# A change to a kernel

A Trainium2 kernel in raw Bass. Each change is traced through the code before it is run; then its result is given, and at the end why.

## The inputs

From the reference program:

~~~python
kernel_name = 'mk_cond_resid_d4_seqx_r8_8d15ba'
~~~

The reference program's inputs, by name, type and shape:

~~~text
x: float32 [128, 32, 128]
cond_1024: float32 [128, 128]
L0_cond_W_f: float32 [128, 128]
L0_cond_b_f: float32 [128]
L0_cond_W_i: float32 [128, 128]
L0_cond_b_i: float32 [128]
L0_cond_W_h: float32 [128, 128]
L0_cond_b_h: float32 [128]
L1_cond_W_router: float32 [8, 256]
L1_cond_router_bias: float32 [8]
L1_cond_s_w1: float32 [2, 256, 128]
L1_cond_s_w3: float32 [2, 256, 128]
L1_cond_s_w2: float32 [2, 128, 256]
L1_cond_r_w1: float32 [8, 128, 128]
L1_cond_r_w2: float32 [8, 128, 128]
L2_cond_weight: float32 [128, 128]
L3_cond_base_layer: float32 [128, 128]
L3_cond_w1: float32 [128, 128]
L3_cond_b1: float32 [128]
L3_cond_w2: float32 [128, 2048]
L3_cond_b2: float32 [2048]
L3_cond_ln_g: float32 [128]
L3_cond_ln_b: float32 [128]
~~~

## The kernel

This version passes the check below. Parts that the changes do not touch are left out, as marked.

~~~python
from contextlib import ExitStack
import concourse.bass as bass
from concourse import mybir
F32 = mybir.dt.float32
F32R = mybir.dt.float32r
ALU = mybir.AluOpType
ACT = mybir.ActivationFunctionType
AX_X = mybir.AxisListType.X
P = 128
B, S = 128, 32
N = B * S
NE, NS = 8, 4
RANK = 8
EPS = 1e-8
LN_EPS = 1e-5
GATE_EPS = 1e-9
BIG = 1e30
BANK = 512
TILES = ((0, 512), (512, 1024), (1536, 1024), (2560, 1024), (3584, 512))
NT = len(TILES)
T = 1024
TB = T // S
PAD = S + 1
NK = NS + NE
LAG = 3
NTT = N // P
GP = B // 16
V_BF, V_BI, V_BH, V_LNG, V_LNB, V_B1, V_B2 = 0, 1, 2, 3, 4, 5, 6
V_COLS = V_B2 + 2 * RANK
UP, SIDE, XUP, XDOWN, DOWN = 0, NS, 2 * NS, 2 * NS + NE, 2 * NS + 2 * NE
SPLIT_BLOCKS = 2 * NS + NE
SPLIT = (6, 7, 8, 9, 10)
W1C = (3 * NS + 2 * NE) * P
GATES_AT, MOD_AT, RANK_AT, LAST_AT = 2, 5, 7, 9
H_AT, XA_AT, XB_AT, XBT_AT = 3, 5, 6, 8
USES = ["f0", "i0", "c0", "f1", "i1", "ae", "logits0"]
for _t in range(NT):
    for _k in range(NK):
        if _k == GATES_AT:
            USES.append(f"gates{_t}")
        USES.append(f"z{_t}.{_k}")
        if _k < NS:
            USES.append(f"g{_t}.{_k}")
        if _k == 0 and _t + 1 < NT:
            USES.append(f"c{_t + 1}")
        if _t == 0:
            USES += {H_AT: ["h"], XA_AT: ["xa"], XB_AT: ["xb"], XBT_AT: ["xbT"]}.get(_k, [])
        else:
            USES += {MOD_AT: [f"mod{_t - 1}"], RANK_AT: [f"rank{_t - 1}"], LAST_AT: [f"last{_t - 1}"]}.get(_k, [])
    if _t + 1 < NT:
        USES.append(f"logits{_t + 1}")
    if _t + 2 < NT:
        USES += [f"f{_t + 2}", f"i{_t + 2}"]
USES += [f"mod{NT - 1}", f"rank{NT - 1}", f"last{NT - 1}"]
PAIRS = 3
PLACE = {name: (i % PAIRS, i // PAIRS) for i, name in enumerate(USES)}
def build(nc, xT, w0, w1, w2, w3, cond, condT, wr, vec, rbias, outT, gates_dram):
    with ExitStack() as ctx:
        def sb(name, shape, dt=F32):
            return ctx.enter_context(nc.sbuf_tensor(name, shape, dt))
        def sem(name):
            return ctx.enter_context(nc.semaphore(name))
        X = sb("X", [P, N])
        xs_hi = [sb(f"xs_hi{i}", [P, T], F32R) for i in range(2)]
        xs_lo = [sb(f"xs_lo{i}", [P, T], F32R) for i in range(2)]
        w1_hi = sb("w1_hi", [P, SPLIT_BLOCKS * P], F32R)
        w1_lo = sb("w1_lo", [P, SPLIT_BLOCKS * P], F32R)
        wd_sb = sb("wd_sb", [P, NK * P])
# ... lines 69 to 72 left out
        x0_lo = sb("x0_lo", [P, T], F32R)
        w0_hi = sb("w0_hi", [P, 3 * P], F32R)
        w0_lo = sb("w0_lo", [P, 3 * P], F32R)
        wd_hi = sb("wd_hi", [P, len(SPLIT) * P], F32R)
# ... lines 77 to 85 left out
        post = sb("post", [P, 3 * T])
        w0_sb = sb("w0_sb", [P, 3 * P])
        w2_sb = sb("w2_sb", [P, 2 * P])
        w3_sb = sb("w3_sb", [P, P + 2 * P * RANK])
        XA = sb("XA", [P, T])
        XBT = sb("XBT", [P, T])
# ... lines 92 to 101 left out
        BT = P // S
# ... lines 103 to 120 left out
        XB = um
        gate_rows = [g_rows[:, e, :] for e in range(6)] + [w3_sb[:, P + i * T:P + (i + 1) * T] for i in range(2)]
        assert B * RANK == T and SPLIT_BLOCKS * P <= 2 * T
        class Layer0:
            def __init__(self, t):
                n = TILES[t][1]
                self.nb, self.n, self.pn = n // S, n, n // S * PAD
                if t == 0:
                    rows = g_rows[:, :, :].rearrange("p a b -> p (a b)")
                    self.F, self.C = rows[:, 0:n], rows[:, n:2 * n]
                    self.G, self.Sum, self.fp, self.seeds = (rows[:, i * T:i * T + self.pn] for i in range(1, 5))
                else:
                    self.F, self.C = Fb[:, 0:n], Cb[:, 0:n]
                    self.G, self.Sum, self.fp, self.seeds = (b[:, 0:self.pn] for b in (Gb, Sb, fp, seeds))
                self.ones, self.mask = ones_R[:, 0:self.pn], mask_H[:, 0:n]
            def steps(self, padded):
                return padded.rearrange("p (b s) -> p b s", s=PAD)[:, :, 1:PAD]
        layer0 = [Layer0(t) for t in range(NT)]
        class Route:
            def __init__(self, t):
                nt = TILES[t][1] // P
                self.nt, self.w = nt, nt * NE
                self.S, self.SEL, self.OH1, self.OH2, self.TMP = (
                    route[:, i, 0:nt * NE].rearrange("p (t e) -> p t e", e=NE) for i in range(5))
                self.flat_S = route[:, 0, 0:nt * NE]
                self.by_e = route[:, 5, 0:nt * NE]
                self.out = self.by_e.rearrange("p (e t) -> p t e", e=NE)
                self.red = red[:, :, 0:nt]
        routes = [Route(t) for t in range(NT)]
        pair = [ctx.enter_context(nc.psum_tensor(f"pair{i}", [P, T], F32)) for i in range(PAIRS)]
        acc = ctx.enter_context(nc.psum_tensor("acc", [P, T], F32))
# ... lines 152 to 177 left out
        w0_rounded, w0_split, wd_rounded, wd_split = (
            sem("w0_rounded"), sem("w0_split"), sem("wd_rounded"), sem("wd_split"))
# ... lines 180 to 184 left out
        END = NT - 1
        END_N = TILES[END][1]
        END_PIECES = [(h, slice(h * END_N // 2, (h + 1) * END_N // 2)) for h in range(2)]
        def at(h):
            return slice(h * BANK, h * BANK + END_N // 2)
        def tile(buf, t):
            c0, n = TILES[t]
            return buf[:, c0:c0 + n]
        def by_batch(ap):
            return ap.rearrange("p (b s) -> p b s", s=S)
        def per_batch(tab, c0, n):
            return tab[:, c0 // S:(c0 + n) // S].unsqueeze(2).to_broadcast([P, n // S, S])
        def w1_of(i):
            return w1_hi[:, i * P:(i + 1) * P], w1_lo[:, i * P:(i + 1) * P]
        def w1_third(i):
            return slice(i * NE * P, (i + 1) * NE * P)
        def wait_filled(eng, name):
            s, n = PLACE[name]
            eng.wait_ge(filled[s], n + 1)
            return pair[s], drained[s]
        def wait_drained(eng, name):
            s, n = PLACE[name]
            eng.wait_ge(drained[s], n + 1)
        def take_pair(pe, name):
            s, n = PLACE[name]
            if n > 0:
                pe.wait_ge(drained[s], n)
            return pair[s], filled[s]
        def split_count(t, k):
            return (t - 1) * len(SPLIT) + SPLIT.index(k) + 1
        def split_before(t, k):
            c = split_count(t, k) - LAG - 1
            return (c // len(SPLIT) + 1, SPLIT[c % len(SPLIT)]) if c >= 0 else None
        block = ctx.enter_context(nc.Block())
        @block.sync
        def _(sp):
            sp.dma_start(w0_sb[:, :], w0).then_inc(w0_in, 16)
            sp.dma_start(condT_sb[:, :], condT).then_inc(small_in, 16)
            sp.dma_start(wr_sb[:, :], wr).then_inc(small_in, 16)
# ... lines 224 to 232 left out
            for t in range(NT):
                c0, n = TILES[t]
                at = gates_dram[NE * c0:NE * (c0 + n)]
                wait_drained(sp, f"gates{t}")
                sp.dma_start(at.rearrange("(r c) -> r c", c=P), gates_T[0:routes[t].w, :]).then_inc(gates_out, 16)
                sp.wait_ge(gates_out, 16 * (t + 1))
# ... lines 239 to 248 left out
            for h, c in END_PIECES:
                sp.wait_ge(end_y, h + 1)
                sp.dma_start(tile(outT, END)[:, c], y[:, c]).then_inc(y_out, 16)
            sp.wait_ge(y_out, 16 * (NT + 1))
        @block.gpsimd
        def _(pool):
# ... lines 255 to 268 left out
            def seed(t):
                l, b0 = layer0[t], TILES[t][0] // S
                nc.gpsimd.tensor_copy(l.seeds.rearrange("p (b s) -> p b s", s=PAD)[:, :, 0:1],
                                      condT_sb[:, b0:b0 + l.nb].unsqueeze(2)).then_inc(seeded, 1)
# ... lines 273 to 292 left out
            nc.gpsimd.affine_select(out=own[:, :, :], in_=own[:, :, :], compare_op=ALU.is_ge, fill=0.0,
                                    base=RANK - 1, pattern=[[RANK, 16], [0, S]],
                                    channel_multiplier=-1).then_inc(own_ready, 1)
            for t in range(2, NT):
                pool.wait_ge(init_scan, t)
                seed(t)
        @block.scalar
        def _(a):
            a.dma_start(tile(X, 0), tile(xT, 0)).then_inc(x_in[0], 16)
            a.dma_start(vec_sb[:, :], vec).then_inc(vec_in, 16)
            a.preload_act_table_set("sigmoid_and_others")
            a.wait_ge(vec_in, 16)
            a.wait_ge(const_step, 2)
            def gates(t):
                l = layer0[t]
                if t >= 2:
                    a.wait_ge(x1_ready, t)
                ps, read = wait_filled(a, f"f{t}")
                nc.scalar.activation(l.F, ps[:, 0:l.n], ACT.Sigmoid, bias=vec_sb[:, V_BF:V_BF + 1]).then_inc(read, 1)
                ps, read = wait_filled(a, f"i{t}")
                nc.scalar.activation(l.G[:, 0:l.n], ps[:, 0:l.n], ACT.Sigmoid,
                                     bias=vec_sb[:, V_BI:V_BI + 1]).then_inc(read, 1)
            def reciprocal(t):
                l = layer0[t]
                a.wait_ge(gate_sum, t + 1)
                nc.scalar.activation(l.Sum[:, 0:l.n], l.Sum[:, 0:l.n], ACT.Ln).then_inc(log_sum, 1)
                a.wait_ge(log_sum, t + 1)
                nc.scalar.activation(l.Sum[:, 0:l.n], l.Sum[:, 0:l.n], ACT.Exp, scale=-1.0).then_inc(recip_sum, 1)
            def add_eps(t):
                l = layer0[t]
                a.wait_ge(f_normed, t + 1)
                nc.scalar.activation(l.steps(l.fp), l.steps(l.fp), ACT.Identity,
                                     bias=eps_c[:, 0:1]).then_inc(f_padded, 1)
            def scores(t):
                ps, read = wait_filled(a, f"logits{t}")
                nc.scalar.activation(routes[t].flat_S, ps[:, 0:routes[t].w], ACT.Sigmoid).then_inc(read, 1)
            def store_gates(t):
                ps, read = wait_filled(a, f"gates{t}")
                if t > 0:
                    a.wait_ge(gates_out, 16 * t)
                nc.scalar.copy(gates_T[0:routes[t].w, :], ps[0:routes[t].w, 0:P]).then_inc(read, 1)
            def activate(t, k):
                n = TILES[t][1]
                ps, read = wait_filled(a, f"z{t}.{k}")
                old = (t, k - 4) if k >= 4 else (t - 1, k + NK - 4)
                if old[0] >= 1 and old[1] in SPLIT:
                    a.wait_ge(hid_lo, split_count(*old))
                elif old[0] >= 0:
                    a.wait_ge(chunk_done, old[0] * NK + old[1] + 1)
                nc.scalar.activation(act[:, k % 4, 0:n], ps[:, 0:n], ACT.Silu if k < NS else ACT.Gelu).then_inc(read, 1)
            def round_hidden(t, k):
                n = TILES[t][1]
                a.wait_ge(gated, t * NE + k - NS + 1)
                before = split_before(t, k)
                if before is not None:
                    a.wait_ge(chunk_done, before[0] * NK + before[1] + 1)
                i = (split_count(t, k) - 1) % LAG
                nc.scalar.copy(h_hi[:, i, 0:n], act[:, k % 4, 0:n]).then_inc(hid_hi, 1)
            def round_first_input(t):
                a.wait_ge(x_in[t], 16)
                if t > 2:
                    wait_filled(a, f"c{t - 1}")
                nc.scalar.copy(x0_hi[:, 0:TILES[t][1]], tile(X, t)).then_inc(x0_rounded, 1)
            def round_input(t):
                a.wait_ge(x1_ready, t + 1)
                if t >= 3:
                    wait_filled(a, f"z{t - 2}.{NK - 1}")
                nc.scalar.copy(xs_hi[t % 2][:, 0:TILES[t][1]], tile(X, t)).then_inc(x1_hi, 1)
            def round_w1(i):
                a.wait_ge(w1_in[i], 16)
                nc.scalar.copy(w1_hi[:, w1_third(i)], w1_raw[:, w1_third(i)]).then_inc(w1_rounded, 1)
            def generated(name, dst, col):
                ps, read = wait_filled(a, name)
                for r in range(RANK):
                    done = nc.scalar.activation(dst.rearrange("p (b r) -> p r b", r=RANK)[:, r, :],
                                                ps[:, r * B:(r + 1) * B], ACT.Identity,
                                                bias=vec_sb[:, col + r:col + r + 1])
                done.then_inc(read, 1)
            def output(t):
                n = TILES[t][1]
                ps, read = wait_filled(a, f"last{t}")
                nc.scalar.copy(y[:, 0:n], ps[:, 0:n]).then_inc(read, 1)
            gates(0)
            a.preload_act_table_set("natural_log_exp_and_others")
            reciprocal(0)
            a.wait_ge(ln_var, 1)
            nc.scalar.activation(rs[:, 0:1], mv[:, 1:2], ACT.Ln, bias=eps_c[:, 1:2]).then_inc(ln_log, 1)
            a.wait_ge(d_full, 1)
            nc.scalar.activation(dT[:, :], d_ps, ACT.Ln, bias=eps_c[:, 0:1]).then_inc(d_log, 1)
            add_eps(0)
            a.wait_ge(ln_log, 1)
            nc.scalar.activation(rs[:, 1:2], rs[:, 0:1], ACT.Exp, scale=-0.5).then_inc(ln_rs, 1)
            a.wait_ge(d_log, 1)
            nc.scalar.activation(dT[:, :], dT[:, :], ACT.Exp, scale=-0.5).then_inc(d_ready, 1)
            a.preload_act_table_set("sigmoid_and_others")
            gates(1)
            for t in range(NT):
                if t > 0:
                    a.preload_act_table_set("sigmoid_and_others")
                scores(t)
                if t > 0 and t + 1 < NT:
                    gates(t + 1)
                if t + 1 < NT:
                    a.preload_act_table_set("natural_log_exp_and_others")
                    reciprocal(t + 1)
                a.preload_act_table_set("silu_and_others")
                for k in range(NS):
                    activate(t, k)
                    if k == (2 if t == 0 else 1) and t + 1 < NT:
                        add_eps(t + 1)
                    if k == 2:
                        store_gates(t)
                a.preload_act_table_set("gelu_and_others")
                for k in range(NS, NK):
                    if t == 0 and k == 4:
                        ps, read = wait_filled(a, "h")
                        nc.scalar.activation(hT[:, :], ps[:, 0:B], ACT.Gelu,
                                             bias=vec_sb[:, V_B1:V_B1 + 1]).then_inc(read, 1)
                    activate(t, k)
                    if t > 0 and k - 1 in SPLIT:
                        round_hidden(t, k - 1)
                    if k == 6 and t + 2 < NT:
                        round_first_input(t + 2)
                    if t == 0:
                        if k == XA_AT:
                            generated("xa", XA[:, :], V_B2)
                        if k == XB_AT:
                            generated("xb", XB, V_B2 + RANK)
                        if k == XBT_AT:
                            ps, read = wait_filled(a, "xbT")
                            nc.scalar.copy(XBT[:, :], ps[:, :]).then_inc(read, 1)
                        if k in (7, 8):
                            round_w1(k - 7)
                        if k == 9:
                            nc.scalar.copy(w0_hi[:, :], w0_sb[:, :]).then_inc(w0_rounded, 1)
                        if k == 10:
                            a.wait_ge(wd_in, 16)
                            c = slice((SPLIT[0] - NS) * P, (SPLIT[-1] + 1 - NS) * P)
                            nc.scalar.copy(wd_hi[:, :], wd_sb[:, c]).then_inc(wd_rounded, 1)
                    if k == 8 and t + 1 < NT:
                        round_input(t + 1)
                    if k == LAST_AT + 1 and t > 0:
                        output(t - 1)
            ps = pair[PLACE[f"last{END}"][0]]
            for h, c in END_PIECES:
                a.wait_ge(end_last, h + 1)
                nc.scalar.copy(y[:, c], ps[:, at(h)]).then_inc(end_y, 1)
        @block.vector
        def _(v):
            v.wait_ge(ident_ready, 1)
            nc.vector.tensor_reduce(fourth[:, :], ident[:, :].rearrange("p (t q) -> p q t", q=BT), AX_X,
                                    ALU.add).then_inc(fourth_ready, 1)
            v.wait_ge(fourth_ready, 1)
            nc.vector.tensor_copy(quarter[:, :, :],
                                  fourth[:, :].unsqueeze(2).to_broadcast([P, BT, S])).then_inc(cl_spread, 1)
            def modulation():
                v.wait_ge(small_in, 16 * 2)
                v.wait_ge(w2_in, 16)
                nc.vector.tensor_scalar(ysT[:, :], condT_sb[:, :], float(P) ** -0.5, None, ALU.mult).then_inc(mod_in, 1)
                nc.vector.tensor_tensor(wsq[:, :], w2_sb[:, 0:P], w2_sb[:, 0:P], ALU.mult).then_inc(mod_in, 1)
                nc.vector.tensor_tensor(w2_sb[:, P:2 * P], w2_sb[:, P:2 * P], ident[:, :], ALU.add).then_inc(w2_ready, 1)
                v.wait_ge(mod_in, 1)
                nc.vector.tensor_tensor(ysq[:, :], ysT[:, :], ysT[:, :], ALU.mult).then_inc(mod_in, 1)
                v.wait_ge(cond_in, 16)
                nc.vector.bn_stats(st6[:, :], cond_sb[:, :]).then_inc(ln_stats, 1)
                v.wait_ge(ln_stats, 1)
                nc.vector.bn_aggr(mv[:, :], st6[:, :]).then_inc(ln_var, 1)
            def sum_gates(t):
                l = layer0[t]
                wait_drained(v, f"f{t}")
                wait_drained(v, f"i{t}")
                nc.vector.scalar_tensor_tensor(out=l.Sum[:, 0:l.n], in0=l.F, scalar=EPS, in1=l.G[:, 0:l.n],
                                               op0=ALU.add, op1=ALU.add).then_inc(gate_sum, 1)
            def candidate(t):
                l = layer0[t]
                ps, read = wait_filled(v, f"c{t}")
                wait_drained(v, f"i{t}")
                nc.vector.scalar_tensor_tensor(out=l.C, in0=ps[:, 0:l.n], scalar=vec_sb[:, V_BH:V_BH + 1],
                                               in1=l.G[:, 0:l.n], op0=ALU.add, op1=ALU.mult).then_inc(read, 1)
            def normalise(t):
                l = layer0[t]
                v.wait_ge(recip_sum, t + 1)
                nc.vector.tensor_tensor(l.steps(l.fp), by_batch(l.F), by_batch(l.Sum[:, 0:l.n]),
                                        ALU.mult).then_inc(f_normed, 1)
                wait_drained(v, f"c{t}")
                nc.vector.tensor_tensor(l.C, l.C, l.Sum[:, 0:l.n], ALU.mult).then_inc(info, 1)
            def scan_initial(t):
                l = layer0[t]
                v.wait_ge(f_padded, t + 1)
                v.wait_ge(seeded, t + 1)
                v.wait_ge(info, t + 1)
                nc.vector.tensor_tensor_scan(l.Sum, l.fp, l.seeds, 0.0, ALU.mult, ALU.add).then_inc(init_scan, 1)
            def scan_scaling(t):
                l = layer0[t]
                nc.vector.tensor_tensor_scan(l.G[:, ::-1], l.fp[:, ::-1], l.ones[:, ::-1], 1.0, ALU.mult,
                                             ALU.add).then_inc(scaling, 1)
            def add_initial(t):
                l = layer0[t]
                v.wait_ge(init_scan, t + 1)
                nc.vector.tensor_tensor(by_batch(tile(X, t)), by_batch(tile(X, t)), l.steps(l.Sum),
                                        ALU.add).then_inc(x_initial, 1)
            def weigh(t):
                l = layer0[t]
                v.wait_ge(scaling, t + 1)
                nc.vector.tensor_tensor(by_batch(l.C), by_batch(l.C), l.steps(l.G), ALU.mult).then_inc(weighed, 1)
            def accumulate(t):
                l = layer0[t]
                v.wait_ge(weighed, t + 1)
                nc.vector.tensor_tensor_scan(l.F, l.mask, l.C, 0.0, ALU.mult, ALU.add).then_inc(hidden, 1)
            def first_residual(t):
                l = layer0[t]
                v.wait_ge(hidden, t + 1)
                v.wait_ge(x_initial, t + 1)
                nc.vector.tensor_tensor(tile(X, t), tile(X, t), l.F, ALU.add).then_inc(x1_ready, 1)
            def split_input(t):
                n = TILES[t][1]
                v.wait_ge(x1_hi, t)
                nc.vector.tensor_tensor(xs_lo[t % 2][:, 0:n], tile(X, t), xs_hi[t % 2][:, 0:n].bitcast(F32),
                                        ALU.subtract).then_inc(x1_lo, 1)
            def split_w1(i):
                v.wait_ge(w1_rounded, i + 1)
                c = w1_third(i)
                nc.vector.tensor_tensor(w1_lo[:, c], w1_raw[:, c], w1_hi[:, c].bitcast(F32),
                                        ALU.subtract).then_inc(w1_split, 1)
            steps = [0]
            def link(ins):
                beside(ins)
                v.wait_ge(route_step, steps[0])
            def beside(ins):
                steps[0] += 1
                ins.then_inc(route_step, 1)
            def over_e(r, m):
                return m.unsqueeze(2).to_broadcast([P, r.nt, NE])
            def each_t(r, m):
                return m.unsqueeze(1).to_broadcast([P, r.nt, NE])
            def best(r, one_hot, m, f):
                link(nc.vector.tensor_reduce(m, r.SEL, AX_X, ALU.max))
                link(nc.vector.tensor_tensor(one_hot, r.SEL, over_e(r, m), ALU.is_equal))
                link(nc.vector.tensor_tensor(one_hot, one_hot, each_t(r, rank_e[:, :]), ALU.mult))
                link(nc.vector.tensor_reduce(f, one_hot, AX_X, ALU.max))
                link(nc.vector.tensor_tensor(one_hot, one_hot, over_e(r, f), ALU.is_equal))
            def route_first(t):
                r = routes[t]
                wait_drained(v, f"logits{t}")
                link(nc.vector.tensor_tensor(r.SEL, r.S, each_t(r, rb_sb[:, :]), ALU.add))
                best(r, r.OH1, r.red[:, 0, :], r.red[:, 1, :])
            def route_second(t):
                r = routes[t]
                link(nc.vector.scalar_tensor_tensor(out=r.SEL, in0=r.OH1, scalar=-BIG, in1=r.SEL,
                                                    op0=ALU.mult, op1=ALU.add))
                best(r, r.OH2, r.red[:, 2, :], r.red[:, 3, :])
            def route_gates(t):
                r = routes[t]
                total, share, half = r.red[:, 4, :], r.red[:, 5, :], r.red[:, 0, :]
                link(nc.vector.tensor_tensor(r.OH1, r.OH1, r.OH2, ALU.add))
                link(nc.vector.tensor_tensor(r.TMP, r.S, r.OH1, ALU.mult))
                link(nc.vector.tensor_reduce(total, r.TMP, AX_X, ALU.add))
                beside(nc.vector.tensor_scalar(half, total, GATE_EPS, 0.5, ALU.is_le, ALU.mult))
                link(nc.vector.tensor_scalar(share, total, GATE_EPS, None, ALU.add))
                link(nc.vector.reciprocal(share, share))
                link(nc.vector.scalar_tensor_tensor(out=share, in0=total, scalar=GATE_EPS, in1=share,
                                                    op0=ALU.is_gt, op1=ALU.mult))
                beside(nc.vector.tensor_tensor(r.TMP, r.TMP, over_e(r, share), ALU.mult))
                link(nc.vector.tensor_tensor(r.OH1, r.OH1, over_e(r, half), ALU.mult))
                if t > 0:
                    wait_filled(v, f"gates{t - 1}")
                nc.vector.tensor_tensor(r.out, r.TMP, r.OH1, ALU.add).then_inc(gates_made, 1)
            def multiply(t, k):
                n = TILES[t][1]
                wait_drained(v, f"z{t}.{k}")
                h = act[:, k % 4, 0:n]
                if k >= NS:
                    e = k - NS
                    v.wait_ge(gates_in[e], 16 * (t + 1))
                    nc.vector.tensor_tensor(h, h, gate_rows[e][:, 0:n], ALU.mult).then_inc(gated, 1)
                    return
                ps, read = wait_filled(v, f"g{t}.{k}")
                nc.vector.scalar_tensor_tensor(out=h, in0=ps[:, 0:n], scalar=0.5, in1=h, op0=ALU.mult,
                                               op1=ALU.mult).then_inc(read, 1)
            def split_hidden(t, k):
                n = TILES[t][1]
                c = split_count(t, k)
                i = (c - 1) % LAG
                v.wait_ge(hid_hi, c)
                nc.vector.tensor_tensor(h_lo[:, i, 0:n], act[:, k % 4, 0:n], h_hi[:, i, 0:n].bitcast(F32),
                                        ALU.subtract).then_inc(hid_lo, 1)
            def split_first_input(t):
                n = TILES[t][1]
                v.wait_ge(x0_rounded, t - 1)
                nc.vector.tensor_tensor(x0_lo[:, 0:n], tile(X, t), x0_hi[:, 0:n].bitcast(F32),
                                        ALU.subtract).then_inc(x0_split, 1)
            def second_residual(t):
                c0, n = TILES[t]
                v.wait_ge(chunk_done, (t + 1) * NK)
                if t > 0:
                    wait_filled(v, f"last{t - 1}")
                nc.vector.scalar_tensor_tensor(out=x2[:, 0:n], in0=acc[:, 0:n], scalar=0.25, in1=tile(X, t),
                                               op0=ALU.mult, op1=ALU.add).then_inc(x2_ready, 1)
                v.wait_ge(x2_ready, t + 1)
                nc.vector.tensor_tensor(by_batch(xm[:, 0:n]), by_batch(x2[:, 0:n]), per_batch(ysT, c0, n),
                                        ALU.mult).then_inc(xm_ready, 1)
            def third_residual(t):
                c0, n = TILES[t]
                if t == 0:
                    v.wait_ge(d_ready, 1)
                ps, read = wait_filled(v, f"mod{t}")
                nc.vector.tensor_tensor(by_batch(x3[:, 0:n]), by_batch(ps[:, 0:n]), per_batch(dT, c0, n),
                                        ALU.mult).then_inc(read, 1)
                wait_drained(v, f"mod{t}")
                nc.vector.tensor_tensor(x3[:, 0:n], x3[:, 0:n], x2[:, 0:n], ALU.add).then_inc(x3_ready, 1)
            def mask_rank(t):
                n = TILES[t][1]
                if t == 0:
                    v.wait_ge(own_ready, 3)
                else:
                    v.wait_ge(y_out, 16 * t)
                ps, read = wait_filled(v, f"rank{t}")
                nc.vector.tensor_tensor(um[:, 0:n].rearrange("p (g n) -> p g n", n=BANK),
                                        ps[:, 0:n].rearrange("p (g n) -> p g n", n=BANK),
                                        own[:, :, :].rearrange("p b s -> p (b s)").unsqueeze(1)
                                        .to_broadcast([P, n // BANK, BANK]), ALU.mult).then_inc(read, 1)
            sum_gates(0)
            modulation()
            candidate(0)
            v.wait_ge(tile_mask, 3)
            v.wait_ge(cl_full, 1)
# ... lines 619 to 622 left out
            normalise(0)
            scan_initial(0)
            v.wait_ge(scan_consts, 16)
            scan_scaling(0)
            add_initial(0)
            weigh(0)
            v.wait_ge(ln_rs, 1)
            nc.vector.tensor_scalar(xn[:, :], cond_sb[:, :], mv[:, 0:1], rs[:, 1:2], ALU.subtract,
                                    ALU.mult).then_inc(ln_out, 1)
            accumulate(0)
            first_residual(0)
            ps, read = wait_filled(v, "ae")
            nc.vector.tensor_scalar(aeT[:, :], ps[:, 0:B], vec_sb[:, V_LNG:V_LNG + 1], vec_sb[:, V_LNB:V_LNB + 1],
                                    ALU.mult, ALU.add).then_inc(read, 1)
            sum_gates(1)
            v.wait_ge(rbias_in, 16)
            for t in range(NT):
                more = t + 1 < NT
                route_first(t)
                route_second(t)
                if t > 0 and more:
                    sum_gates(t + 1)
                route_gates(t)
                if t > 0 and more:
                    candidate(t + 1)
                    normalise(t + 1)
                for k in range(NK):
                    multiply(t, k)
                    if t > 0 and k - 1 in SPLIT:
                        split_hidden(t, k - 1)
                    if t == 1 and k == 5:
                        v.wait_ge(wd_rounded, 1)
                        c = slice((SPLIT[0] - NS) * P, (SPLIT[-1] + 1 - NS) * P)
                        nc.vector.tensor_tensor(wd_lo[:, :], wd_sb[:, c], wd_hi[:, :].bitcast(F32),
                                                ALU.subtract).then_inc(wd_split, 1)
                    if t == 0 and k == 10:
                        v.wait_ge(w0_rounded, 1)
                        nc.vector.tensor_tensor(w0_lo[:, :], w0_sb[:, :], w0_hi[:, :].bitcast(F32),
                                                ALU.subtract).then_inc(w0_split, 1)
                    if k == 8 and t + 2 < NT:
                        split_first_input(t + 2)
                    if t > 0:
                        if k == 0:
                            second_residual(t - 1)
                        if k == MOD_AT + 1:
                            third_residual(t - 1)
                        if k == RANK_AT + 1:
                            mask_rank(t - 1)
                    if t == 0:
                        if k == 0:
                            candidate(1)
                        if k == 1:
                            normalise(1)
                        if k == 3:
                            scan_initial(1)
                        if k == 4:
                            scan_scaling(1)
                        if k == 5:
                            add_initial(1)
                            weigh(1)
                        if k == 6:
                            accumulate(1)
                        if k == 7:
                            first_residual(1)
                        if k == 9:
                            split_input(1)
                        if k in (9, 10):
                            split_w1(k - 9)
                    elif more:
                        if k == 1:
                            scan_initial(t + 1)
                        if k == 2:
                            scan_scaling(t + 1)
                        if k == 3:
                            add_initial(t + 1)
                        if k == 4:
                            weigh(t + 1)
                        if k == 5:
                            accumulate(t + 1)
                        if k == 7:
                            first_residual(t + 1)
                        if k == 9:
                            split_input(t + 1)
            c0, n = TILES[END]
            for h, c in END_PIECES:
                p0, pn = c0 + c.start, c.stop - c.start
                v.wait_ge(chunk_done, NT * NK)
                wait_filled(v, f"last{END - 1}")
                nc.vector.scalar_tensor_tensor(out=x2[:, c], in0=acc[:, c], scalar=0.25, in1=tile(X, END)[:, c],
                                               op0=ALU.mult, op1=ALU.add).then_inc(end_x2, 1)
                v.wait_ge(end_x2, h + 1)
                nc.vector.tensor_tensor(by_batch(xm[:, c]), by_batch(x2[:, c]), per_batch(ysT, p0, pn),
                                        ALU.mult).then_inc(end_xm, 1)
            ps = pair[PLACE[f"mod{END}"][0]]
            for h, c in END_PIECES:
                p0, pn = c0 + c.start, c.stop - c.start
                v.wait_ge(end_mod, h + 1)
                nc.vector.tensor_tensor(by_batch(x3[:, c]), by_batch(ps[:, at(h)]), per_batch(dT, p0, pn),
                                        ALU.mult).then_inc(end_mul, 1)
# ... lines 722 to 730 left out
        def _(pe):
            def pieces(n):
                return [slice(i, i + BANK) for i in range(0, n, BANK)]
            def split_product(ps, w_hi, w_lo, x_hi, x_lo, n, first=True, last=True, before_lo=None):
                for w, x in ((w_hi, x_hi), (w_lo, x_hi), (w_hi, x_lo)):
                    if x is x_lo and before_lo is not None:
                        before_lo()
                    for c in pieces(n):
                        mm = nc.tensor.matmul(ps[:, c], w, x[:, c], start=first and w is w_hi and x is x_hi,
                                              stop=last and x is x_lo)
                return mm
            def whole_product(ps, w, x, n, first=True, last=True):
                for c in pieces(n):
                    mm = nc.tensor.matmul(ps[:, c], w, x[:, c], start=first, stop=last)
                return mm
            def project(t, m):
                ps, full = take_pair(pe, f"{'fic'[m]}{t}")
                pe.wait_ge(x_in[t], 16)
                c = slice(m * P, (m + 1) * P)
                if t < 2:
                    whole_product(ps, w0_sb[:, c], tile(X, t), TILES[t][1]).then_inc(full, 1)
                else:
                    pe.wait_ge(w0_split, 1)
                    pe.wait_ge(x0_split, t - 1)
                    split_product(ps, w0_hi[:, c], w0_lo[:, c], x0_hi, x0_lo, TILES[t][1]).then_inc(full, 1)
            def logits(t):
                r = routes[t]
                t0 = TILES[t][0] // P
                ps, full = take_pair(pe, f"logits{t}")
                nc.tensor.matmul(ps[:, 0:r.w], quarter[:, :, :].rearrange("p q s -> p (q s)"),
                                 cl_sb[:, t0:t0 + r.nt, :].rearrange("p t e -> p (t e)"), start=True, stop=False)
                pe.wait_ge(x1_ready, t + 1)
                for i in range(r.nt):
                    mm = nc.tensor.matmul(ps[:, i * NE:(i + 1) * NE], X[:, (t0 + i) * P:(t0 + i + 1) * P],
                                          wr_sb[:, 0:NE], start=False, stop=(i == r.nt - 1))
                mm.then_inc(full, 1)
            def raw_of(i):
                return w1_raw[:, i * P:(i + 1) * P]
            def fill(t, k):
                n = TILES[t][1]
                up, side = (UP + k if k < NS else XUP + k - NS), SIDE + k
                ps, full = take_pair(pe, f"z{t}.{k}")
                if t == 0:
                    if k == 0:
                        pe.wait_ge(w1_in[0], 16)
                    if k == NS:
                        pe.wait_ge(w1_in[1], 16)
                    whole_product(ps, raw_of(up), tile(X, 0), n).then_inc(full, 1)
                else:
                    if k == 0:
                        pe.wait_ge(x1_hi, t)
                        pe.wait_ge(w1_split, 1)
                    if t == 1 and k == NS:
                        pe.wait_ge(w1_split, 2)
                    split_product(ps, *w1_of(up), xs_hi[t % 2], xs_lo[t % 2], n,
                                  before_lo=(lambda: pe.wait_ge(x1_lo, t)) if k == 0 else None).then_inc(full, 1)
                if k >= NS:
                    return
                ps, full = take_pair(pe, f"g{t}.{k}")
                if t == 0:
                    whole_product(ps, raw_of(side), tile(X, 0), n).then_inc(full, 1)
                else:
                    split_product(ps, *w1_of(side), xs_hi[t % 2], xs_lo[t % 2], n).then_inc(full, 1)
            def collect(t, k, half=None):
                n = TILES[t][1]
                first, last = k == 0, k == NK - 1
                if k < NS:
                    wait_drained(pe, f"g{t}.{k}")
                else:
                    pe.wait_ge(gated, t * NE + k - NS + 1)
                i = NE + k if k < NS else k - NS
                if t == 0 or k not in SPLIT:
                    mm = whole_product(acc, wd_sb[:, i * P:(i + 1) * P], act[:, k % 4, :], n, first, last)
                else:
                    count, w = split_count(t, k), slice(SPLIT.index(k) * P, (SPLIT.index(k) + 1) * P)
                    i = (count - 1) % LAG
                    pe.wait_ge(hid_hi, count)
                    if count == 1:
                        pe.wait_ge(wd_split, 1)
                    mm = split_product(acc, wd_hi[:, w], wd_lo[:, w], h_hi[:, i, :], h_lo[:, i, :], n, first, last,
                                       before_lo=lambda: pe.wait_ge(hid_lo, count))
                mm.then_inc(chunk_done, 1)
            def transpose_gates(t):
                r = routes[t]
                ps, full = take_pair(pe, f"gates{t}")
                pe.wait_ge(gates_made, t + 1)
                nc.tensor.transpose(ps[0:r.w, 0:P], r.by_e, ident[:, :]).then_inc(full, 1)
            def modulated(t):
                n = TILES[t][1]
                ps, full = take_pair(pe, f"mod{t}")
                pe.wait_ge(xm_ready, t + 1)
                whole_product(ps, w2_sb[:, 0:P], xm, n).then_inc(full, 1)
            def grouped(ps, w, x, c0, n, first=True, last=True):
                for c in pieces(n):
                    g = (c0 + c.start) // BANK
                    mm = nc.tensor.matmul(ps[:, c], w[:, g * P:(g + 1) * P], x[:, c], start=first, stop=last)
                return mm
            def rank_products(t):
                c0, n = TILES[t]
                ps, full = take_pair(pe, f"rank{t}")
                if t == 0:
                    wait_drained(pe, "xa")
                pe.wait_ge(x3_ready, t + 1)
                grouped(ps, XA, x3, c0, n).then_inc(full, 1)
            def last_products(t):
                c0, n = TILES[t]
                ps, full = take_pair(pe, f"last{t}")
                if t == 0:
                    pe.wait_ge(w2_ready, 1)
                    wait_drained(pe, "xbT")
                whole_product(ps, w2_sb[:, P:2 * P], x3, n, last=False)
                wait_drained(pe, f"rank{t}")
                grouped(ps, XBT, um, c0, n, first=False).then_inc(full, 1)
            def generate(i, name):
                ps, full = take_pair(pe, name)
                for r in range(RANK):
                    c = P + (i * RANK + r) * P
                    mm = nc.tensor.matmul(ps[:, r * B:(r + 1) * B], w3_sb[:, c:c + P], hT[:, :], start=True, stop=True)
                mm.then_inc(full, 1)
            pe.wait_ge(w0_in, 16)
            for m in range(3):
                project(0, m)
            pe.wait_ge(mod_in, 3)
            nc.tensor.matmul(d_ps, wsq[:, :], ysq[:, :], start=True, stop=True).then_inc(d_full, 1)
            pe.wait_ge(small_in, 16 * 2)
            nc.tensor.matmul(cl_ps, condT_sb[:, :], wr_sb[:, NE:2 * NE], start=True, stop=True).then_inc(cl_full, 1)
            for m in range(2):
                project(1, m)
            pe.wait_ge(ln_out, 1)
            pe.wait_ge(ident_ready, 1)
            ps, full = take_pair(pe, "ae")
            nc.tensor.transpose(ps[:, 0:P], xn[:, :], ident[:, :]).then_inc(full, 1)
            pe.wait_ge(cl_spread, 2)
            logits(0)
            pe.wait_ge(d_ready, 1)
            for t in range(NT):
                for k in range(NK):
                    if k == GATES_AT:
                        transpose_gates(t)
                    fill(t, k)
                    if k == 0:
                        if t + 1 < NT:
                            project(t + 1, 2)
                        if t > 0:
                            for i in range(NK - LAG, NK):
                                collect(t - 1, i)
                    if k >= LAG:
                        if k == LAG and t > 0:
                            pe.wait_ge(x2_ready, t)
                        if t == 0 and k == LAG:
                            pe.wait_ge(wd_in, 16)
                        collect(t, k - LAG)
                    if t == 0:
                        if k == H_AT:
                            wait_drained(pe, "ae")
                            pe.wait_ge(w3_in, 16)
                            ps, full = take_pair(pe, "h")
                            nc.tensor.matmul(ps[:, 0:B], w3_sb[:, 0:P], aeT[:, :], start=True,
                                             stop=True).then_inc(full, 1)
# ... lines 890 to 892 left out
                        if k == XB_AT:
                            generate(1, "xb")
                        if k == XBT_AT:
                            wait_drained(pe, "xb")
                            ps, full = take_pair(pe, "xbT")
                            for g in range(GP):
                                mm = nc.tensor.transpose(ps[:, g * P:(g + 1) * P], XB[:, g * P:(g + 1) * P], ident[:, :])
                            mm.then_inc(full, 1)
                    else:
                        if k == MOD_AT:
                            modulated(t - 1)
                        if k == RANK_AT:
                            rank_products(t - 1)
                        if k == LAST_AT:
                            last_products(t - 1)
                if t + 1 < NT:
                    logits(t + 1)
                if t + 2 < NT:
                    project(t + 2, 0)
                    project(t + 2, 1)
            c0, n = TILES[END]
            for k in range(NK - LAG, NK):
                collect(END, k)
            g = slice(c0 // BANK * P, (c0 // BANK + 1) * P)
            ps, _ = take_pair(pe, f"mod{END}")
            for h, c in END_PIECES:
                pe.wait_ge(end_xm, h + 1)
                nc.tensor.matmul(ps[:, at(h)], w2_sb[:, 0:P], xm[:, c], start=True, stop=True).then_inc(end_mod, 1)
            ps, _ = take_pair(pe, f"rank{END}")
            for h, c in END_PIECES:
                pe.wait_ge(end_x3, h + 1)
                nc.tensor.matmul(ps[:, at(h)], XA[:, g], x3[:, c], start=True, stop=True).then_inc(end_rank, 1)
            ps, _ = take_pair(pe, f"last{END}")
            for h, c in END_PIECES:
                nc.tensor.matmul(ps[:, at(h)], w2_sb[:, P:2 * P], x3[:, c], start=True, stop=False)
                pe.wait_ge(end_um, h + 1)
                nc.tensor.matmul(ps[:, at(h)], XBT[:, g], um[:, c], start=False, stop=True).then_inc(end_last, 1)
def kernel(x, cond_1024, L0_cond_W_f, L0_cond_b_f, L0_cond_W_i, L0_cond_b_i, L0_cond_W_h, L0_cond_b_h,
# ... lines 931 to 936 left out
    def a(v):
        return np.asarray(v)
    def blocks(w):
        return [w[i].T for i in range(w.shape[0])]
# ... lines 941 to 960 left out
    args = [nc.dram_tensor(name, v.shape, mybir.dt.from_np(v.dtype), kind="ExternalInput").ap()
            for name, v in arrays.items()]
    out = nc.dram_tensor("outT", (P, N), F32, kind="ExternalOutput").ap()
    gates_dram = nc.dram_tensor("gates_dram", (NE * N,), F32, kind="Internal").ap()
# ... lines 965 to 968 left out
~~~

## The check

Each version is built for the chip and then run in the instruction-level simulator with its race detector on. The run must end, and the outputs must be finite and agree with the reference within bounds. A version can fail by a data race, a semaphore race, a deadlock, NaN or inf, wrong values, a read of memory that it has not written, or a refusal by the build. The simulator fills memory that was never written with NaN and refuses most reads of bytes that still belong to an earlier tile.

## Change 1, to the kernel above

~~~diff
--- before.py
+++ after.py
@@ -31,7 +31,8 @@
 SPLIT_BLOCKS = 2 * NS + NE
 SPLIT = (6, 7, 8, 9, 10)
 W1C = (3 * NS + 2 * NE) * P
-GATES_AT, MOD_AT, RANK_AT, LAST_AT = 2, 5, 7, 9
+GATES_AT, MOD_AT, RANK_AT, LAST_AT = 1, 4, 6, 8
+SIGMOID_AT = 9
 H_AT, XA_AT, XB_AT, XBT_AT = 3, 5, 6, 8
 USES = ["f0", "i0", "c0", "f1", "i1", "ae", "logits0"]
 for _t in range(NT):
@@ -41,16 +42,18 @@
         USES.append(f"z{_t}.{_k}")
         if _k < NS:
             USES.append(f"g{_t}.{_k}")
-        if _k == 0 and _t + 1 < NT:
-            USES.append(f"c{_t + 1}")
+        if _t == 0 and _k == 0:
+            USES.append("c1")
         if _t == 0:
             USES += {H_AT: ["h"], XA_AT: ["xa"], XB_AT: ["xb"], XBT_AT: ["xbT"]}.get(_k, [])
         else:
             USES += {MOD_AT: [f"mod{_t - 1}"], RANK_AT: [f"rank{_t - 1}"], LAST_AT: [f"last{_t - 1}"]}.get(_k, [])
-    if _t + 1 < NT:
-        USES.append(f"logits{_t + 1}")
-    if _t + 2 < NT:
-        USES += [f"f{_t + 2}", f"i{_t + 2}"]
+        if _k == SIGMOID_AT and _t + 1 < NT:
+            USES.append(f"logits{_t + 1}")
+        if _k == SIGMOID_AT and _t + 2 < NT:
+            USES += [f"f{_t + 2}", f"i{_t + 2}"]
+        if _k == SIGMOID_AT + 1 and _t + 2 < NT:
+            USES.append(f"c{_t + 2}")
 USES += [f"mod{NT - 1}", f"rank{NT - 1}", f"last{NT - 1}"]
 PAIRS = 3
 PLACE = {name: (i % PAIRS, i // PAIRS) for i, name in enumerate(USES)}
@@ -386,12 +389,9 @@
             nc.scalar.activation(dT[:, :], dT[:, :], ACT.Exp, scale=-0.5).then_inc(d_ready, 1)
             a.preload_act_table_set("sigmoid_and_others")
             gates(1)
+            scores(0)
+            nc.scalar.copy(w0_hi[:, :], w0_sb[:, :]).then_inc(w0_rounded, 1)
             for t in range(NT):
-                if t > 0:
-                    a.preload_act_table_set("sigmoid_and_others")
-                scores(t)
-                if t > 0 and t + 1 < NT:
-                    gates(t + 1)
                 if t + 1 < NT:
                     a.preload_act_table_set("natural_log_exp_and_others")
                     reciprocal(t + 1)
@@ -400,7 +400,7 @@
                     activate(t, k)
                     if k == (2 if t == 0 else 1) and t + 1 < NT:
                         add_eps(t + 1)
-                    if k == 2:
+                    if k == GATES_AT:
                         store_gates(t)
                 a.preload_act_table_set("gelu_and_others")
                 for k in range(NS, NK):
@@ -423,16 +423,20 @@
                             nc.scalar.copy(XBT[:, :], ps[:, :]).then_inc(read, 1)
                         if k in (7, 8):
                             round_w1(k - 7)
-                        if k == 9:
-                            nc.scalar.copy(w0_hi[:, :], w0_sb[:, :]).then_inc(w0_rounded, 1)
                         if k == 10:
                             a.wait_ge(wd_in, 16)
                             c = slice((SPLIT[0] - NS) * P, (SPLIT[-1] + 1 - NS) * P)
                             nc.scalar.copy(wd_hi[:, :], wd_sb[:, c]).then_inc(wd_rounded, 1)
                     if k == 8 and t + 1 < NT:
                         round_input(t + 1)
-                    if k == LAST_AT + 1 and t > 0:
+                    if k == LAST_AT and t > 0:
                         output(t - 1)
+                    if k == SIGMOID_AT and t + 1 < NT:
+                        a.preload_act_table_set("sigmoid_and_others")
+                        scores(t + 1)
+                        if t + 2 < NT:
+                            gates(t + 2)
+                        a.preload_act_table_set("gelu_and_others")
             ps = pair[PLACE[f"last{END}"][0]]
             for h, c in END_PIECES:
                 a.wait_ge(end_last, h + 1)
@@ -588,6 +592,8 @@
                     wait_filled(v, f"last{t - 1}")
                 nc.vector.scalar_tensor_tensor(out=x2[:, 0:n], in0=acc[:, 0:n], scalar=0.25, in1=tile(X, t),
                                                op0=ALU.mult, op1=ALU.add).then_inc(x2_ready, 1)
+            def modulate(t):
+                c0, n = TILES[t]
                 v.wait_ge(x2_ready, t + 1)
                 nc.vector.tensor_tensor(by_batch(xm[:, 0:n]), by_batch(x2[:, 0:n]), per_batch(ysT, c0, n),
                                         ALU.mult).then_inc(xm_ready, 1)
@@ -636,15 +642,12 @@
                                     ALU.mult, ALU.add).then_inc(read, 1)
             sum_gates(1)
             v.wait_ge(rbias_in, 16)
+            route_first(0)
+            route_second(0)
+            route_gates(0)
             for t in range(NT):
                 more = t + 1 < NT
-                route_first(t)
-                route_second(t)
                 if t > 0 and more:
-                    sum_gates(t + 1)
-                route_gates(t)
-                if t > 0 and more:
-                    candidate(t + 1)
                     normalise(t + 1)
                 for k in range(NK):
                     multiply(t, k)
@@ -655,15 +658,15 @@
                         c = slice((SPLIT[0] - NS) * P, (SPLIT[-1] + 1 - NS) * P)
                         nc.vector.tensor_tensor(wd_lo[:, :], wd_sb[:, c], wd_hi[:, :].bitcast(F32),
                                                 ALU.subtract).then_inc(wd_split, 1)
-                    if t == 0 and k == 10:
+                    if t == 0 and k == 2:
                         v.wait_ge(w0_rounded, 1)
                         nc.vector.tensor_tensor(w0_lo[:, :], w0_sb[:, :], w0_hi[:, :].bitcast(F32),
                                                 ALU.subtract).then_inc(w0_split, 1)
-                    if k == 8 and t + 2 < NT:
-                        split_first_input(t + 2)
                     if t > 0:
                         if k == 0:
                             second_residual(t - 1)
+                        if k == 1:
+                            modulate(t - 1)
                         if k == MOD_AT + 1:
                             third_residual(t - 1)
                         if k == RANK_AT + 1:
@@ -673,36 +676,34 @@
                             candidate(1)
                         if k == 1:
                             normalise(1)
-                        if k == 3:
-                            scan_initial(1)
-                        if k == 4:
-                            scan_scaling(1)
-                        if k == 5:
-                            add_initial(1)
-                            weigh(1)
+                    if more:
+                        if k == (3 if t == 0 else 1):
+                            scan_initial(t + 1)
+                        if k == (4 if t == 0 else 2):
+                            scan_scaling(t + 1)
+                        if k == (5 if t == 0 else 3):
+                            add_initial(t + 1)
+                        if k == (5 if t == 0 else 4):
+                            weigh(t + 1)
                         if k == 6:
-                            accumulate(1)
-                        if k == 7:
-                            first_residual(1)
-                        if k == 9:
-                            split_input(1)
-                        if k in (9, 10):
-                            split_w1(k - 9)
-                    elif more:
-                        if k == 1:
-                            scan_initial(t + 1)
-                        if k == 2:
-                            scan_scaling(t + 1)
-                        if k == 3:
-                            add_initial(t + 1)
-                        if k == 4:
-                            weigh(t + 1)
-                        if k == 5:
                             accumulate(t + 1)
                         if k == 7:
                             first_residual(t + 1)
+                        if k == 8 and t + 2 < NT:
+                            split_first_input(t + 2)
                         if k == 9:
                             split_input(t + 1)
+                        if k == SIGMOID_AT + 1:
+                            route_first(t + 1)
+                            if t + 2 < NT:
+                                sum_gates(t + 2)
+                            route_second(t + 1)
+                        if k == SIGMOID_AT + 2:
+                            if t + 2 < NT:
+                                candidate(t + 2)
+                            route_gates(t + 1)
+                    if t == 0 and k in (9, 10):
+                        split_w1(k - 9)
             c0, n = TILES[END]
             for h, c in END_PIECES:
                 p0, pn = c0 + c.start, c.stop - c.start
@@ -869,9 +870,9 @@
                         transpose_gates(t)
                     fill(t, k)
                     if k == 0:
-                        if t + 1 < NT:
-                            project(t + 1, 2)
-                        if t > 0:
+                        if t == 0:
+                            project(1, 2)
+                        else:
                             for i in range(NK - LAG, NK):
                                 collect(t - 1, i)
                     if k >= LAG:
@@ -905,11 +906,14 @@
                             rank_products(t - 1)
                         if k == LAST_AT:
                             last_products(t - 1)
-                if t + 1 < NT:
-                    logits(t + 1)
-                if t + 2 < NT:
-                    project(t + 2, 0)
-                    project(t + 2, 1)
+                    if k == SIGMOID_AT:
+                        if t + 1 < NT:
+                            logits(t + 1)
+                        if t + 2 < NT:
+                            project(t + 2, 0)
+                            project(t + 2, 1)
+                    if k == SIGMOID_AT + 1 and t + 2 < NT:
+                        project(t + 2, 2)
             c0, n = TILES[END]
             for k in range(NK - LAG, NK):
                 collect(END, k)
~~~

### Trace

1. The hunks in order.
- Constants: GATES/MOD/RANK/LAST_AT become 1, 4, 6, 8. `SIGMOID_AT = 9` is new.
- `USES`: logits, f and i of later tiles move from the tile end to k=9. c moves to k=10, and only c1 stays at k=0. This renumbers pair slots and the `filled`/`drained` counts.
- ACT: `scores(0)` and the `w0_hi` copy go ahead of the loop. `scores(t+1)` and `gates(t+2)` move to k=9, `output` to k=8, `store_gates` to k=1.
- DVE: `modulate` is split out and runs at k=1. Routing of t+1, `sum_gates(t+2)` and `candidate(t+2)` move to k=10 and 11. The w0 split moves to k=2 and `accumulate` to k=6.
- PE: logits and project 0/1 move to k=9, project 2 to k=10.

2. Does PE take pairs in the order of `USES`? For t=0 the list runs f0 i0 c0 f1 i1 ae logits0 (0 to 6), z0=7, g0=8, c1=9, gates0=10, z1, g1, and so on to z8, xbT, z9, logits1, f2, i2, z10, c2, z11. PE issues `fill(0,0)`, `project(1, 2)`, then `transpose_gates(0)` before `fill(0,1)`. At k=9 it issues fill, logits and two projects. At k=10 it issues fill, then project 2.
For t=1 to 2 the list runs z0 g0 gates z1 g1 z2 g2 z3 g3 z4 mod z5 z6 rank z7 z8 last z9 logits f i z10 c z11. PE's extra calls at k=4, 6 and 8 come after the fill, as listed. Tile 3 lacks f, i and c; tile 4 lacks logits too and ends with mod, rank, last. The orders agree.

3. Can a pair be waited for by the engine that must free it? Use i needs use i-3 drained.
- t=0: g1 needs c1, drained by `candidate(1)` at DVE k=0. z2 needs gates0, drained by `store_gates(0)` at ACT k=1. f2 needs xbT, drained at ACT k=8.
- Middle tile: rank needs mod (DVE k=5) and last needs rank (DVE k=7). f needs last, now drained by `output` at ACT k=8, before ACT reaches `gates` at k=9. i needs z9, z10 needs logits, c needs f, z11 needs i. The next z0 needs z10 and the next g0 needs c, drained by `candidate` at DVE k=11.
- Last tiles: after tile 3, z0 needs logits4. In the tail mod needs z9, rank z10, last z11.
Every drain precedes the blocked point in its own queue.

4. Does ACT at k=8 to 9 form a cycle with DVE and PE? `round_input(t+1)` waits `x1_ready` t+2, made by `first_residual(t+1)` at DVE k=7. That point needs `mask_rank(t-1)`, which needs rank filled at PE k=6. PE there waits `x3_ready`, made at DVE k=5 by `third_residual(t-1)`. None of this needs ACT past k=7.
ACT then waits last, filled at PE k=8 after rank is drained. At k=9 PE's `logits(t+1)` waits the same `x1_ready`, already due. `project(t+2, 0)` waits `x0_split` t+1, from DVE k=8 after ACT's `round_first_input` at k=6. That one waits c{t+1}, projected at k=10 of the previous tile. DVE k=8 needs only `activate(t,8)`, ahead of `output`. No cycle.

5. Do hidden-chunk waits still precede the new blocks? `activate(t,10)` needs chunk 6: on t=0 through `collect(0,6)` at PE k=9 before logits; later through `hid_lo` of 6 at DVE k=7. `round_hidden(t,9)` at ACT k=10 needs `collect(t,6)`, also at PE k=9 before logits. `activate(t+1,2)` needs `hid_lo` of (t,10), given at DVE k=11 before candidate and routing. These are satisfiable.

6. Can `gates(t+2)` overwrite live layer buffers? Tiles 1 and up share Fb and Gb. The wait is `a.wait_ge(x1_ready, t)` with argument t+2. For t=0 that is 2, reached by `first_residual(1)`; for t=2 it is 4, reached by `first_residual(3)`. By then `weigh` has read G and `first_residual` has read F. `sum_gates(t+2)` at DVE k=10 writes Sb after `add_initial(t+1)` read it. `candidate` at k=11 writes Cb after `accumulate` at k=6. Both have explicit drained waits for the ACT data.

7. What of the reciprocal chain? `reciprocal(t+1)` opens loop t and waits `gate_sum` t+2. For t=0 `sum_gates(1)` precedes the loop; for t=1 `sum_gates(2)` ran at k=10 of tile 0. `normalise(t+1)` waits `recip_sum` and `wait_drained(v, f"c{t}")`. `add_eps(t+1)` at ACT k=1 waits `f_normed`, and DVE issues normalise before k=0. On t=0 `add_eps(1)` stays at k=2, after `normalise(1)` at DVE k=1.

8. Can early routing spoil gates of tile t? `scores(t+1)` writes route slot 0, read by `route_gates(t)`. Logits t+1 were filled only after `x1_ready` t+2, which DVE signals after that routing. The TMP product was itself awaited by `link`. `route_gates(t+1)` writes slot 5 after `wait_filled(v, f"gates{t - 1}")`, evaluated for tile t, so the transpose has read it. `transpose_gates` waits `gates_made`. Gate rows are refilled only after `route_gates(t+1)`, which follows `multiply(t,11)` on DVE. The row-load waits are left out.

9. Are moved w0 and x0 reads supplied? ACT's `w0_hi` copy follows `wait_filled` on f0, and PE filled f0 after `w0_in`. DVE's w0 split waits `w0_rounded`, and PE waits `w0_split` at project 2. `x0_hi` is rewritten only after c of the preceding tile filled. `x0_lo` inherits that through `x0_rounded`. Project 2 at k=10 comes before the next round at k=6.

10. Does splitting `modulate` drop a wait? It keeps `v.wait_ge(x2_ready, t + 1)`. Overwriting xm needs the preceding `modulated` finished: `second_residual`, earlier on DVE, waits last of the preceding tile, filled after it on PE. The same wait covers x3 and um. `mask_rank` keeps its `y_out` wait.

11. Could semaphore counts mix? `drained[s]` is incremented by ACT or DVE, but use n+1 of a slot is filled only after `pe.wait_ge(drained[s], n)`, so increments are chained. `filled` comes from PE alone; the Trainium skill states that matmuls complete in program order.

12. Tables: sigmoid is loaded before scores and gates at k=9, and gelu afterwards. `scores(0)` follows `gates(1)` under the sigmoid set. Copies serve in any set, as the Trainium skill says for cheap filler functions.

13. Aliases among scratch buffers and the output stores of `sp` are left out. No printed line shows Fb, Cb, Gb or Sb sharing bytes with something live at k=9 to 11.

14. No fault was found. The riskiest new access is ACT writing Fb and Gb at k=9 while the previous tile's layer is finishing; the `x1_ready` wait with value t+2 closes it. The tightest pair dependency, f on last, is met by moving `output` to k=8. The forecast is a pass, with remaining doubt on unseen aliases.

Verdict before the run: it passes the check (chance of passing: 85 in 100).

### Result

The version passed the check.

## Why change 1 passed

A near version deadlocked:

~~~text
DeadlockException: Deadlock detected!
simulate(): machine quiescent with 30 timeline(s) still parked — deadlock:
  core 0 I-1347: parked on SemWait { wait: SyncWait { sync_type: semaphore, id: 125, ant_name: Some("pair_drained1"), wait_mode: sem_ge_imm, wait_value: Some(4), wait_reg: None }, receive_overhead_ns: 29 }
  core 0 I-209: parked on SemWait { wait: SyncWait { sync_type: semaphore, id: 146, ant_name: Some("init_scan"), wait_mode: sem_ge_imm, wait_value: Some(2), wait_reg: None }, receive_overhead_ns: 35 }
[cut]
~~~

From that version to this one:

~~~diff
--- before.py
+++ after.py
@@ -401,5 +401,5 @@
                     if k == (2 if t == 0 else 1) and t + 1 < NT:
                         add_eps(t + 1)
-                    if k == 2:
+                    if k == GATES_AT:
                         store_gates(t)
                 a.preload_act_table_set("gelu_and_others")
~~~

The rule comes from the code: a pair use may be taken only when the use three places earlier is drained, by `pe.wait_ge(drained[s], n)`. In this version `gates0` is use 10 and `z0.2` is use 13, both in slot 1. PE's `fill(0,2)` therefore needs `drained[1]` at 4, and the fourth drain of that slot is `store_gates(0)`. The line `if k == GATES_AT:`, with `GATES_AT` 1, runs that drain on ACT before `activate(0,2)`.

The near version had `if k == 2:`. ACT then reached `activate(0,2)` first and waited for `z0.2` to be filled. PE waited for `gates0` to be drained, behind that same instruction in ACT's stream. The message shows `pair_drained1` parked at value 4, which is the value of that wait. The message names no engine; `wait_drained(sp, f"gates{t}")` waits for the same value at t=0, but I-1347 is likely PE, and either wait lacks the same drain. The second entry, `init_scan` at 2, is likely Pool's `pool.wait_ge(init_scan, t)` for t=2, a consequence: `scan_initial(1)` comes at DVE k=3, and DVE stops at `multiply(0,2)`.

The passing kernel also had `if k == 2:`. There `GATES_AT` was 2, so `gates0` was use 12, and the use needing it was `z0.3`, use 15. ACT drained at k=2, before `activate(0,3)`.

On a chip. No chip run of this version is shown, and a pass in the simulator leaves that open.

The trace in hindsight. The forecast was right. Step 3 decided it: "z2 needs gates0, drained by `store_gates(0)` at ACT k=1", which is the line the near version lacks. Step 2 gave the indices that prove it, `gates0=10` among them. Two details are false, without harm to the forecast. Step 4 says that DVE k=8 needs only `activate(t,8)`; for t > 0 `split_hidden(t,7)` there also waits `hid_hi` from `round_hidden(t,7)`, which ACT also runs ahead of `output`, and `multiply(t,8)` waits `gates_in`. Step 5 gives `hid_lo` of (t,10) for `activate(t+1,2)`; at t=0 that wait is on `chunk_done`, met by `collect(0,10)` at PE k=0 of tile 1. Step 14 ranked other places as riskier, the Fb and Gb writes and the use of f on last, and did not single out this drain, though step 3 had closed it. The pass settles, for the simulator only, the doubt of step 13 on aliases and output stores, and that of step 8 on the row-load waits; these rested on left-out lines.

To carry over. When a fill moves to an earlier point in a ring of PSUM pairs, recount which later use takes its slot. Then check that its drain stands in the consuming engine's order ahead of that engine's wait for that later use.
